# Computing the per-token expert weights on the Vector engine in the routed-expert phase, with its step counting and its planner cost

A Trainium2 kernel in raw Bass, reviewed for correctness before it was run.

## The reference

~~~python
import numpy as np
import jax
import jax.numpy as jnp
def _softmax(x, axis=-1):
    return jax.nn.softmax(x, axis=axis)
def _gelu(x):
    return jax.nn.gelu(x, approximate=True)
def _silu(x):
    return jax.nn.silu(x)
def _sigmoid(x):
    return jax.nn.sigmoid(x)
def _layernorm(x, axis=-1, eps=1e-05):
    m = jnp.mean(x, axis=axis, keepdims=True)
    v = jnp.var(x, axis=axis, keepdims=True)
    return (x - m) / jnp.sqrt(v + eps)
def _scatter_add(tgt, idx, src, axis=0):
    return tgt.at[idx].add(src)
def _segment_sum(src, seg, n):
    return jax.ops.segment_sum(src, seg, n)
kernel_name = 'mk_hybrid_d1_jaxref_r8_85aea2'
def setup_inputs(seed: int=0):
    np.random.seed(seed)
    _w = jnp.asarray
    def _L0_attn_a_setup():
        import jax, jax.numpy as jnp
        import numpy as np
        B, S, E, H = (2, 256, 256, 16)
        D = E // H
        NEG = -1e+30
        def alibi_slopes(n_heads):
            return jnp.asarray(2.0 ** (-8.0 * np.arange(1, n_heads + 1) / n_heads), dtype=jnp.float32)
        key = jax.random.key(seed)
        ks = jax.random.split(key, 5)
        sc = 0.02
        return {'x': jax.random.normal(ks[0], (B, S, E), dtype=jnp.float32), 'Wq': jax.random.normal(ks[1], (E, E), dtype=jnp.float32) * sc, 'Wk': jax.random.normal(ks[2], (E, E), dtype=jnp.float32) * sc, 'Wv': jax.random.normal(ks[3], (E, E), dtype=jnp.float32) * sc, 'Wo': jax.random.normal(ks[4], (E, E), dtype=jnp.float32) * sc, 'bo': jnp.zeros((E,), dtype=jnp.float32)}
    _L0_attn_a_in = _L0_attn_a_setup()
    def _L0_attn_b_setup():
        import jax, jax.numpy as jnp
        import numpy as np
        B, S, D_IN = (2, 256, 256)
        D_OUT, DL, H = (256, 64, 16)
        DH = D_OUT // H
        key = jax.random.key(seed)
        ks = jax.random.split(key, 20)
        g = lambda k, shp: jax.random.normal(k, shp, dtype=jnp.float32) * 0.02
        return {'x': jax.random.normal(ks[0], (B, S, D_IN), dtype=jnp.float32), 'wq_w': g(ks[1], (D_IN, D_OUT)), 'wq_b': g(ks[2], (D_OUT,)), 'wk_w': g(ks[3], (D_IN, D_OUT)), 'wk_b': g(ks[4], (D_OUT,)), 'wkl_w': g(ks[5], (D_OUT, DL)), 'wkl_b': g(ks[6], (DL,)), 'wv_w': g(ks[7], (D_IN, D_OUT)), 'wv_b': g(ks[8], (D_OUT,)), 'wvl_w': g(ks[9], (D_OUT, DL)), 'wvl_b': g(ks[10], (DL,)), 'upk_w': g(ks[11], (H, DL, DH)), 'upk_b': g(ks[12], (H, DH)), 'upv_w': g(ks[13], (H, DL, DH)), 'upv_b': g(ks[14], (H, DH)), 'wo_w': g(ks[15], (D_OUT, D_OUT)), 'wo_b': g(ks[16], (D_OUT,))}
    _L0_attn_b_in = _L0_attn_b_setup()
    def _L0_ffn_setup():
        import jax, jax.numpy as jnp
        import numpy as np
        H = 256
        E = 64
        I = 64
        SI = 64
        TOP_K = 8
        B, T = (2, 64)
        key = jax.random.key(seed)
        ks = jax.random.split(key, 8)
        s = 0.02
        return {'h': jax.random.normal(ks[0], (B, T, H), jnp.float32), 'gate_w': jax.random.normal(ks[1], (E, H), jnp.float32) * s, 'gu_w': jax.random.normal(ks[2], (E, 2 * I, H), jnp.float32) * s, 'dp_w': jax.random.normal(ks[3], (E, H, I), jnp.float32) * s, 'sh_gate_w': jax.random.normal(ks[4], (SI, H), jnp.float32) * s, 'sh_up_w': jax.random.normal(ks[5], (SI, H), jnp.float32) * s, 'sh_down_w': jax.random.normal(ks[6], (H, SI), jnp.float32) * s, 'sh_gate1_w': jax.random.normal(ks[7], (1, H), jnp.float32) * s}
    _L0_ffn_in = _L0_ffn_setup()
    _d = {'L0_attn_a_x': _L0_attn_a_in['x'], 'L0_attn_a_Wq': _L0_attn_a_in['Wq'], 'L0_attn_a_Wk': _L0_attn_a_in['Wk'], 'L0_attn_a_Wv': _L0_attn_a_in['Wv'], 'L0_attn_a_Wo': _L0_attn_a_in['Wo'], 'L0_attn_a_bo': _L0_attn_a_in['bo'], 'L0_attn_b_wq_w': _L0_attn_b_in['wq_w'], 'L0_attn_b_wq_b': _L0_attn_b_in['wq_b'], 'L0_attn_b_wk_w': _L0_attn_b_in['wk_w'], 'L0_attn_b_wk_b': _L0_attn_b_in['wk_b'], 'L0_attn_b_wkl_w': _L0_attn_b_in['wkl_w'], 'L0_attn_b_wkl_b': _L0_attn_b_in['wkl_b'], 'L0_attn_b_wv_w': _L0_attn_b_in['wv_w'], 'L0_attn_b_wv_b': _L0_attn_b_in['wv_b'], 'L0_attn_b_wvl_w': _L0_attn_b_in['wvl_w'], 'L0_attn_b_wvl_b': _L0_attn_b_in['wvl_b'], 'L0_attn_b_upk_w': _L0_attn_b_in['upk_w'], 'L0_attn_b_upk_b': _L0_attn_b_in['upk_b'], 'L0_attn_b_upv_w': _L0_attn_b_in['upv_w'], 'L0_attn_b_upv_b': _L0_attn_b_in['upv_b'], 'L0_attn_b_wo_w': _L0_attn_b_in['wo_w'], 'L0_attn_b_wo_b': _L0_attn_b_in['wo_b'], 'L0_ffn_gate_w': _L0_ffn_in['gate_w'], 'L0_ffn_gu_w': _L0_ffn_in['gu_w'], 'L0_ffn_dp_w': _L0_ffn_in['dp_w'], 'L0_ffn_sh_gate_w': _L0_ffn_in['sh_gate_w'], 'L0_ffn_sh_up_w': _L0_ffn_in['sh_up_w'], 'L0_ffn_sh_down_w': _L0_ffn_in['sh_down_w'], 'L0_ffn_sh_gate1_w': _L0_ffn_in['sh_gate1_w']}
    _x0 = _d['L0_attn_a_x']
    _d['L0_attn_a_x'] = jax.random.normal(jax.random.fold_in(jax.random.key(seed), 1), (1, 2048, 256), dtype=_x0.dtype)
    del _x0
    return _d
def reference(L0_attn_a_x, L0_attn_a_Wq, L0_attn_a_Wk, L0_attn_a_Wv, L0_attn_a_Wo, L0_attn_a_bo, L0_attn_b_wq_w, L0_attn_b_wq_b, L0_attn_b_wk_w, L0_attn_b_wk_b, L0_attn_b_wkl_w, L0_attn_b_wkl_b, L0_attn_b_wv_w, L0_attn_b_wv_b, L0_attn_b_wvl_w, L0_attn_b_wvl_b, L0_attn_b_upk_w, L0_attn_b_upk_b, L0_attn_b_upv_w, L0_attn_b_upv_b, L0_attn_b_wo_w, L0_attn_b_wo_b, L0_ffn_gate_w, L0_ffn_gu_w, L0_ffn_dp_w, L0_ffn_sh_gate_w, L0_ffn_sh_up_w, L0_ffn_sh_down_w, L0_ffn_sh_gate1_w):
    def _L0_attn_a_ref(x, Wq, Wk, Wv, Wo, bo):
        import jax, jax.numpy as jnp
        import numpy as np
        B, S, E, H = (2, 256, 256, 16)
        D = E // H
        NEG = -1e+30
        def alibi_slopes(n_heads):
            return jnp.asarray(2.0 ** (-8.0 * np.arange(1, n_heads + 1) / n_heads), dtype=jnp.float32)
        b, s, e = x.shape
        q = (x @ Wq).reshape(b, s, H, D).transpose(0, 2, 1, 3)
        k = (x @ Wk).reshape(b, s, H, D).transpose(0, 2, 1, 3)
        v = (x @ Wv).reshape(b, s, H, D).transpose(0, 2, 1, 3)
        scores = jnp.einsum('bhqd,bhkd->bhqk', q, k)
        i = jnp.arange(s)[:, None]
        j = jnp.arange(s)[None, :]
        causal = j <= i
        scores = jnp.where(causal[None, None], scores, NEG)
        bias = alibi_slopes(H)[:, None, None] * (j - i).astype(jnp.float32)
        scores = scores + bias[None]
        scores = scores / jnp.sqrt(jnp.float32(D))
        w = jax.nn.softmax(scores, axis=-1)
        ctx = jnp.einsum('bhqk,bhkd->bqhd', w, v).reshape(b, s, e)
        return ctx @ Wo + bo
    def _L0_attn_b_ref(x, wq_w, wq_b, wk_w, wk_b, wkl_w, wkl_b, wv_w, wv_b, wvl_w, wvl_b, upk_w, upk_b, upv_w, upv_b, wo_w, wo_b):
        import jax, jax.numpy as jnp
        import numpy as np
        B, S, D_IN = (2, 256, 256)
        D_OUT, DL, H = (256, 64, 16)
        DH = D_OUT // H
        b, s, _ = x.shape
        k_lat = (x @ wk_w + wk_b) @ wkl_w + wkl_b
        v_lat = (x @ wv_w + wv_b) @ wvl_w + wvl_b
        q = (x @ wq_w + wq_b).reshape(b, s, H, DH).transpose(0, 2, 1, 3)
        k = jnp.einsum('bsl,hld->bhsd', k_lat, upk_w) + upk_b[None, :, None, :]
        v = jnp.einsum('bsl,hld->bhsd', v_lat, upv_w) + upv_b[None, :, None, :]
        scores = jnp.einsum('bhqd,bhkd->bhqk', q, k) / jnp.sqrt(jnp.float32(DH))
        causal = jnp.tril(jnp.ones((s, s), dtype=bool))
        scores = jnp.where(causal[None, None], scores, -jnp.inf)
        attn = jax.nn.softmax(scores, axis=-1)
        out = jnp.einsum('bhqk,bhkd->bhqd', attn, v)
        out = out.transpose(0, 2, 1, 3).reshape(b, s, D_OUT)
        return out @ wo_w + wo_b
    def _L0_ffn_ref(h, gate_w, gu_w, dp_w, sh_gate_w, sh_up_w, sh_down_w, sh_gate1_w):
        import jax, jax.numpy as jnp
        import numpy as np
        H = 256
        E = 64
        I = 64
        SI = 64
        TOP_K = 8
        B, T = (2, 64)
        Bb, Tt, Hh = h.shape
        x = h.reshape(Bb * Tt, Hh)
        N = x.shape[0]
        logits = x @ gate_w.T
        topv, topi = jax.lax.top_k(logits, TOP_K)
        rw = jax.nn.softmax(topv.astype(jnp.float32), axis=-1).astype(x.dtype)
        W = jnp.zeros((N, E), x.dtype).at[jnp.arange(N)[:, None], topi].set(rw)
        gu = jnp.einsum('nh,eih->nei', x, gu_w)
        gate, up = (gu[..., :I], gu[..., I:])
        inter = jax.nn.silu(gate) * up
        inter_w = inter * W[:, :, None]
        out = jnp.einsum('nei,ehi->nh', inter_w, dp_w)
        sh_inter = jax.nn.silu(x @ sh_gate_w.T) * (x @ sh_up_w.T)
        sh_out = sh_inter @ sh_down_w.T
        sh_g = jax.nn.sigmoid(x @ sh_gate1_w.T)
        out = out + sh_g * sh_out
        return out.reshape(Bb, Tt, Hh)
    x = L0_attn_a_x
    x = x + _L0_attn_a_ref(_layernorm(x, axis=-1), L0_attn_a_Wq, L0_attn_a_Wk, L0_attn_a_Wv, L0_attn_a_Wo, L0_attn_a_bo)
    x = x + _L0_ffn_ref(_layernorm(x, axis=-1), L0_ffn_gate_w, L0_ffn_gu_w, L0_ffn_dp_w, L0_ffn_sh_gate_w, L0_ffn_sh_up_w, L0_ffn_sh_down_w, L0_ffn_sh_gate1_w)
    x = x + _L0_attn_b_ref(_layernorm(x, axis=-1), L0_attn_b_wq_w, L0_attn_b_wq_b, L0_attn_b_wk_w, L0_attn_b_wk_b, L0_attn_b_wkl_w, L0_attn_b_wkl_b, L0_attn_b_wv_w, L0_attn_b_wv_b, L0_attn_b_wvl_w, L0_attn_b_wvl_b, L0_attn_b_upk_w, L0_attn_b_upk_b, L0_attn_b_upv_w, L0_attn_b_upv_b, L0_attn_b_wo_w, L0_attn_b_wo_b)
    x = x + _L0_ffn_ref(_layernorm(x, axis=-1), L0_ffn_gate_w, L0_ffn_gu_w, L0_ffn_dp_w, L0_ffn_sh_gate_w, L0_ffn_sh_up_w, L0_ffn_sh_down_w, L0_ffn_sh_gate1_w)
    return x
_drawn_inputs = setup_inputs
def setup_inputs(seed=0):
    import zlib
    import numpy as np
    out = dict(_drawn_inputs(seed))
    spreads = {'L0_attn_a_bo': (0.0, 0.1)}
    factors = {'L0_attn_a_Wq': 8.0,
     'L0_attn_a_Wk': 8.0,
     'L0_attn_a_Wv': 3.762,
     'L0_attn_a_Wo': 3.757,
     'L0_attn_b_wq_w': 8.0,
     'L0_attn_b_wq_b': 8.0,
     'L0_attn_b_wk_w': 8.0,
     'L0_attn_b_wk_b': 64.0,
     'L0_attn_b_wkl_w': 8.0,
     'L0_attn_b_wkl_b': 64.0,
     'L0_attn_b_wv_w': 8.0,
     'L0_attn_b_wv_b': 8.0,
     'L0_attn_b_wvl_w': 8.0,
     'L0_attn_b_wvl_b': 8.0,
     'L0_attn_b_upk_w': 8.0,
     'L0_attn_b_upk_b': 64.0,
     'L0_attn_b_upv_w': 8.0,
     'L0_attn_b_upv_b': 22.576,
     'L0_attn_b_wo_w': 8.0,
     'L0_attn_b_wo_b': 22.024,
     'L0_ffn_gate_w': 8.0,
     'L0_ffn_gu_w': 8.0,
     'L0_ffn_dp_w': 8.0,
     'L0_ffn_sh_gate_w': 6.824,
     'L0_ffn_sh_up_w': 6.871,
     'L0_ffn_sh_down_w': 6.846,
     'L0_ffn_sh_gate1_w': 8.0}
    for name, (base, spread) in spreads.items():
        noise = np.random.default_rng([zlib.crc32(name.encode()), seed]).standard_normal(out[name].shape)
        drawn = base * np.exp(spread * noise) if base else spread * noise
        out[name] = jnp.asarray(drawn.astype(out[name].dtype))
    for name, factor in factors.items():
        out[name] = (out[name] * factor).astype(out[name].dtype)
    return out
~~~

## The kernel before

This version passed the check below.

Parts that the change does not touch are left out, as marked.

~~~python
from contextlib import ExitStack
import numpy as np
import concourse.bass as bass
from concourse import mybir
F32 = mybir.dt.float32
F32R = mybir.dt.float32r
BF16 = mybir.dt.bfloat16
F16 = mybir.dt.float16
I32 = mybir.dt.int32
U32 = mybir.dt.uint32
ALU = mybir.AluOpType
ACT = mybir.ActivationFunctionType
AX = mybir.AxisListType
P = 128
S = 2048
E = 256
T = S // P
KC = E // P
QB = 512
NB = S // QB
TPB = QB // P
H = 16
D = E // H
DL = 64
EPS = 1e-5
NEG = -1e30
VLOW = -3e38
Q_PLACES, K_PLACES = (slice(0, 2), slice(2, 3)), (slice(0, 3, 2), slice(1, 2))
TERMS = 3
HALF = P // 2
ROW_BIAS = TERMS * D
ROW_MAX = [ROW_BIAS + 2, ROW_BIAS]
GH = 4
G = H // GH
UP, DOWN = list(range(NB)), list(range(NB))[::-1]
BLOCKS = [(g, b) for g in range(G) for b in (UP if g < G - 1 else DOWN)]
NP = 3
FILL = 256
NSTAGE, NSTAGE_HEAD = (8, 6), 4
NMAX, NPV = 3, 1
NCHUNK = 6
NEXP = 64
EI = 64
TOPK = 8
GC = NEXP + 2
EW = KC * 2 * EI + E // 2
HT = T // 2
HALVES = [range(HT, T), range(HT)]
SLOTS = HT * P * TOPK
NG = SLOTS // P
NBLK = 2 * NG
NPAIR = NBLK // 2
NSHARED = T // 2
PAIRS = 2 * NPAIR
PW = 2 * P
NRING, NOUT, NBUF, NFETCH = 5, 2, 2, 3
GATHERS = 4 * NG
EQ = TOPK // 2
SIDE = 2
PIECES = HT * TOPK // EQ
W_SPLITS = [0, 9, 18, 27, 36, 47, 58, NEXP]
EARLY = 4
TEMPS_FROM = 32
LAST_LOAD = 24
SINGLE = 20
OTHER_FROM = NPAIR // 2
W_COLS = {"q": E, "k": E, "v": E, "kl": 2 * DL, "vl": DL, "upk": E, "upv": E}
W_CHUNKS = {"q": KC, "k": KC, "v": KC, "kl": KC, "vl": KC, "upk": 1, "upv": 1}
W_OFF, NWB = {}, 0
# ... lines 70 to 72 left out
NWA = W_OFF["kl"]
W_ORDER = ["q", "k", "v"]
STAGED = ["Q0", "K0", "Q1", "K1"]
PROJECT = ([("Q0", 1), ("K0", 1), ("V", 2), ("Q1", 1), ("K1", 1)],
           [("KM", 2), ("Q0", 1), ("KL", 1), ("VM", 2), ("K0", 1), ("VL", 1), ("Q1", 1), ("K1", 1), ("V", 2)])
SEQUENCE = ([("turn", 0), ("turn", 1), ("project", 0), ("turn", 2), ("project", 1), ("turn", 3), ("project", 2),
# ... lines 79 to 81 left out
EARLY_STEPS = (10, 14, 16, 17, 19, 20, 26, 30, 32, 33, 35, 36, 61, 62)
EARLY_NORM = 40
AHEAD = 2
WARM = {0: 5, 2: 10, 3: 2}
# ... lines 86 to 97 left out
def core_plan():
    SIGNAL, ROWS_BACK, LOAD, CYCLE = 45, 2600, 12000, 2.3
    WEIGHTS, TURN, CTX, PROJECT = 183, 300, 550, 1600
    HALF_LAST = TPB
# ... lines 102 to 155 left out
    def halves(start, widths):
        at_issue = start
        for hh, n in widths:
            weights = max(at_issue, began[hh])
            began[hh] = max(weights + WEIGHTS, ended[hh] + 8)
            ended[hh] = began[hh] + n / CYCLE
            at_issue = weights + 3
        return at_issue
    def whole(end):
# ... lines 165 to 214 left out
            dve = max(dve, act + 50) + 690
            max_bank_free[uses % NMAX] = dve + 50
            uses += 1
            if item[2] == KC - 1:
                contexts_at["turn", g] = dve + 50
        elif kind == "project":
            issue = pe = whole(start + PROJECT)
            dve = max(dve, pe + SIGNAL) + 690
            max_bank_free[uses % NMAX] = dve + 50
            uses += 1
            dve += 5700 * (item[1] % 2)
        elif kind == "qk":
            _, g, b, j, p, e = item
            n = width(b, j)
            issue = halves(start, [(0, n), (1, n)])
            pe = max(ended)
            free = products[e - NP] if e >= NP else 0
            act = max(act, pe + SIGNAL, free) + 170 + 2 * n * 0.832
            exp_bank_free[scored % 2] = act + 50
            scored += 1
            exps[e, p] = act + 50
            if p == 1 and j >= TPB * b:
                pool = max(pool, act + 50) + 740
                exps[e, p] = pool + 50
            if p == 1 and j == T - 1:
                scored_group[g] = pe
        elif kind == "pv":
            _, g, b, j, e = item
            n = width(b, j)
            pe = whole(start + 136 + 4 * n / CYCLE)
            issue = start + 500
            products[e] = pe + SIGNAL
            if j == TPB * (b + 1) - 1:
                act = max(act, pe + SIGNAL) + 600
                summed[g, b] = pv_bank_free = act + 50
                plan.append(("out", g, b))
    return plan
def down_set(n):
    return 0 if n < SINGLE else n % NBUF
def down_before(n):
    return max(k for k in range(n) if down_set(k) == down_set(n))
def expert_plan():
    LAND, STORED, LOADED, SIGNAL, BEHIND = 2.4, 3.2, 6.0, 0.15, 2.5
    COST = {"gather": 1.27, "turn": 0.35, "gate_up": 0.8, "down": 0.5, "index": 0.65, "table": 0.6, "fetch": 1.15,
            "store": 0.4, "silu": 0.4, "out": 0.61, "gate": 0.88, "other": 0.6, "columns": 3.4, "low": 0.75, "high": 0.95, "index_out": 0.3,
            "places": 2.2, "table_out": 0.5, "rows": 2.2, "shares": 4.0, "weights": 1.4, "combine": 0.5}
    FIRST = {"pool": 0.0, "pe": 10.0, "act": 4.5, "dve": 13.0}
    pairs = range(PAIRS)
    map_steps = [("columns", 1)] + [(part, i) for i in range(HT) for part in ("low", "high")]
    map_steps += [("index_out", 1), ("places", 1), ("table_out", 1)]
    pieces = [("shares", 0)]
    for h in range(2):
        pieces += [("rows", h)] + [("weights", i) for i in range(h * PIECES, (h + 1) * PIECES)]
    streams = [("pool", [("gather", m) for m in range(GATHERS)]),
               ("pe", [("index", i) for i in range(HT)] + [("table", 1)]),
               ("pe", [("turn", m) for m in range(2 * NG)]),
               ("pe", [("down", n) for n in pairs]),
               ("pe", [("gate_up", n) for n in pairs]),
               ("act", [("store", m) for m in range(2 * NG)]),
               ("act", [("silu", n) for n in pairs]),
               ("act", [("out", n) for n in pairs]),
               ("act", [("fetch", n) for n in pairs]),
               ("dve", [("gate", n) for n in pairs]),
               ("dve", [("other", n) for n in pairs if n >= OTHER_FROM]),
               ("dve", [("combine", n) for n in range(2 * NG)]),
               ("dve", map_steps),
               ("dve", pieces)]
    free = dict(FIRST)
    done = {}
    def needs(kind, n):
        if kind == "gather":
            if NG <= n < 2 * NG:
                yield "index_out", 1, 0.0
            elif n >= 2 * NG:
                yield "rows", 1, 0.0
                yield "out", NPAIR * (n // NG - 1) - 1, STORED
            if n >= NRING:
                yield ("turn", n - NRING, 0.0) if n < 2 * NG + NRING else ("combine", n - NRING - 2 * NG, 0.0)
        elif kind == "turn":
            yield "gather", n, LAND
            if n >= NBUF:
                yield "store", n - NBUF, 0.0
        elif kind == "index":
            yield "high", n, 0.0
        elif kind == "table":
            yield "places", 1, 0.0
        elif kind == "gate_up":
            h, j = n // NPAIR, n % NPAIR
            yield "fetch", n, 0.0
            if n >= OTHER_FROM:
                yield "other", n, 0.0
# ... lines 306 to 308 left out
        elif kind == "down":
            yield "gate", n, 0.0
            if n == SINGLE + 1 - SINGLE % 2:
                yield "table_out", 1, 0.0
            elif n:
                yield "out", down_before(n), 0.0
# ... lines 315 to 318 left out
        elif kind == "out":
# ... lines 320 to 322 left out
            if n >= LAST_LOAD + NOUT:
                yield "weights", PIECES - 1, STORED
        elif kind in ("fetch", "other"):
            if n >= NFETCH:
                yield "down", n - NFETCH, 0.0
            if 2 * n + 1 >= W_SPLITS[-2]:
                yield "weights", PIECES - 1, LOADED
                yield "out", LAST_LOAD, LOADED
            if n >= NPAIR:
                yield "table_out", 1, 0.0
        elif kind == "store":
            yield "turn", n, 0.0
            if n >= NG:
                yield "gate_up", n // 2, BEHIND
            if n >= TEMPS_FROM:
                yield "index_out", 1, 0.0
                yield "table_out", 1, 0.0
        elif kind == "gate":
            yield "silu", n, 0.0
# ... lines 342 to 345 left out
        elif kind == "low" and n >= 2:
            yield "index", n - 2, 0.0
        elif kind == "table_out":
            yield "table", 1, 0.0
        elif kind == "combine":
            yield "gather", 2 * NG + n, LAND
            yield "weights", PIECES * (n // NG + 1) - 1, 0.0
    def ready(item):
        wanted = list(needs(*item))
# ... lines 355 to 379 left out
def build(nc, A, parts="afbf"):
# ... lines 381 to 383 left out
    with ctx:
        def sem(name):
            return ctx.enter_context(nc.semaphore(name))
        def tile(name, shape, dt=F32, stack=ctx):
            return stack.enter_context(nc.sbuf_tensor(f"{name}_t", shape, dt))
        exp_banks = [ctx.enter_context(nc.psum_tensor(f"exp_banks{i}", [P, 2, QB], F32)) for i in range(2)]
        late_banks = [ctx.enter_context(nc.psum_tensor(f"late_banks{i}", [P, 2, QB], F32)) for i in range(2)]
        max_banks = [late_banks[i // 2][:, i % 2, :] for i in range(NMAX)]
        pv_banks = [late_banks[1][:, 1, :]]
        BANK = [exp_banks[0][:, 0, :], exp_banks[0][:, 1, :], exp_banks[1][:, 0, :], exp_banks[1][:, 1, :],
                *(bank[:, :] for bank in max_banks + pv_banks)]
        NBANK = len(BANK)
        x = tile("x_sb", [P, T, E])
        ident = tile("ident", [P, P])
        ones = tile("ones", [P, 1])
        steps = tile("steps", [P, TOPK])
        token_ids = tile("token_ids", [P, T])
        row_starts = tile("row_starts", [P, 1])
# ... lines 402 to 517 left out
        q_rows = nc.dram_tensor("q_rows", [E, TERMS, S], F32).ap()
        k_rows = nc.dram_tensor("k_rows", [E, TERMS, S], F32).ap()
        slope_parts = nc.dram_tensor("slope_parts", [2, H, S], F32).ap()
        one_rows = nc.dram_tensor("one_rows", [2, S], F32).ap()
        token_rows = [nc.dram_tensor(f"token_rows{f}", [S, E], F32).ap() for f in range(2)]
        expert_rows = [[nc.dram_tensor(f"expert_rows{f}{h}", [NBLK * P, E], F32).ap() for h in range(2)] for f in range(2)]
# ... lines 524 to 614 left out
        WITH_HI = ({"T", "Q0", "Q1", "K0", "K1"}, {"Q0", "Q1", "K0", "K1"})
        BY_SCALAR = {"T", "KM", "VM", "KL", "VL"}
# ... lines 617 to 639 left out
        MIDDLE = [2, 3, 0, 1]
# ... lines 641 to 662 left out
        SQ = len(sq_of)
# ... lines 664 to 669 left out
        MU = len(mu_of)
        PV = len(e_of) // 2
# ... lines 672 to 675 left out
        FRESH_LOADS, LOADS = (4, 2), (6, 4)
# ... lines 677 to 696 left out
        LAT_OF = {"VL": slice(0, DL), "KL": slice(DL, 2 * DL)}
# ... lines 698 to 715 left out
        def experts_dma(sp, f, last, store):
            def load_weights(c):
                cols = slice(W_SPLITS[c] * EW, W_SPLITS[c + 1] * EW)
                sp.dma_start(weights[:, cols], A["experts"][:, cols]).then_inc(weights_in[c], 16)
            sp.dma_start(g_raw, A["router"]).then_inc(g_in, 16)
            sp.dma_start(sh_weights, A["experts"][:, NEXP * EW:(NEXP + 1) * EW]).then_inc(shared_in, 16)
# ... lines 722 to 742 left out
            if last:
                for i, b in enumerate(MIDDLE):
                    sp.wait_ge(combined, (f * T + (i + 1) * TPB) * TOPK)
                    store(b)
        @block.sync
        def _(sp):
            def block_of(a, b):
                return a[b * QB:(b + 1) * QB, :].rearrange("(t p) e -> p t e", p=P)
            def load_bias_rows(sp):
                sp.dma_start(bias_rows[:, :, :], A["bias_rows"].rearrange("(a r) e -> a r e", a=1)
                             .broadcast_to([P, 3, E])).then_inc(bias_in, 16)
            def store(b):
                sp.dma_start(block_of(A["out"], b), x[:, b * TPB:(b + 1) * TPB, :]).then_inc(x_out, 16)
# ... lines 756 to 841 left out
        def inverse_std(pool, n, place):
            if n < len(phases):
                b = order_of[phases[n]][place]
                tiles = slice(b * TPB, (b + 1) * TPB)
                pool.wait_ge(aggr_done, n * T + (place + 1) * TPB)
                pool.tensor_scalar(var_eps[:, tiles], mean_var[:, tiles, 1], EPS, None, ALU.add).then_inc(eps_done, 1)
                pool.wait_ge(eps_done, n * NB + place + 1)
                pool.tensor_tensor(rstd[:, tiles], var_eps[:, tiles], minus_half[:, :].broadcast_to([P, TPB]), ALU.pow)\
                    .then_inc(rstd_done, 1)
        def experts_pool(pool, f):
# ... lines 852 to 867 left out
            def shared_sum(n):
                at = f * NSHARED + n
                pool.wait_ge(shared_scaled, 2 * (at + 1))
                tokens = x[:, 2 * n:2 * n + 2, :]
                pool.tensor_tensor(tokens, tokens, outs[:, n % 2, :, :], ALU.add).then_inc(shared_added, 1)
            for n in range(NSHARED):
                at = f * NSHARED + n
                pool.wait_ge(shared_up, 4 * (at + 1))
                if n >= 2:
                    pool.wait_ge(shared_down, at - 1)
                pool.tensor_tensor(inter[:, n % 2, :], ring[:, n % 2, :], ring[:, 2 + n % 2, :], ALU.mult).then_inc(shared_gated, 1)
                if n:
                    shared_sum(n - 1)
# ... lines 881 to 910 left out
        def _(pool):
# ... lines 912 to 930 left out
            def attention(kind, layer):
# ... lines 932 to 937 left out
                for i, name in enumerate(W_ORDER if layer == 0 else ()):
                    cols = slice(W_OFF[name], W_OFF[name] + W_CHUNKS[name] * W_COLS[name])
                    first = opening and i == 0
                    pool.tensor_tensor(w_hi[:, cols], w_raw[:, cols], ones[:, :].broadcast_to([P, cols.stop - cols.start]),
                                       ALU.mult).then_inc(w_high, 1)
                    if first:
                        inverse_std(pool, 0, 1)
# ... lines 945 to 971 left out
                pool.tensor_tensor(x[:, :, :], x[:, :, :], bias_rows[:, layer:layer + 1, :].broadcast_to([P, T, E]),
                                   ALU.add).then_inc(bias_added, 1)
                place = 0
                for item in plan:
# ... lines 976 to 992 left out
        def experts_act(act, f, keep_turned):
# ... lines 994 to 1021 left out
            for h in range(2):
                act.wait_ge(soft_step, 9 * f + 3 + h)
                act.activation(route[h][:, :, :], route[h][:, :, :], ACT.Exp).then_inc(route_exp, 1)
            act.wait_ge(shared_added, NSHARED * (f + 1))
            fetches, landed = {}, set()
# ... lines 1027 to 1154 left out
        def experts_pe(pe, f, turn, router):
# ... lines 1156 to 1201 left out
            def bases(h):
# ... lines 1203 to 1209 left out
                pe.matmul(misc[:, P + NEXP:2 * P], spare[:, :], ident[0:NEXP, 0:NEXP], start=True, stop=True)\
                    .then_inc(based, 1)
            def index_tile(h, i, out, first, final):
                g = HT * (2 * f + h) + i
                pe.wait_ge(hot_done, 2 * (g + 1))
# ... lines 1215 to 1510 left out
        def experts_dve(dve, f, statistics, normalise, projection):
# ... lines 1512 to 1520 left out
            def masks(h):
                tiles = slice(HALVES[h].start, HALVES[h].stop)
                dve.wait_ge(top_done, HT * (2 * f + h + 1))
                for t in HALVES[h]:
                    dve.match_replace(out=chosen[:, t, :], in_to_replace=top[:, t, :], in_values=logits[:, t, 0:NEXP],
                                      imm_value=VLOW).then_inc(replaced, 1)
# ... lines 1527 to 1529 left out
            def exponents():
                dve.wait_ge(top_done, HT * (2 * f + 2))
                for h in range(2):
                    tiles = slice(HALVES[h].start, HALVES[h].stop)
                    dve.tensor_tensor(route[h][:, :, :], logits[:, tiles, 0:NEXP],
                                      top[:, tiles, 0:1].broadcast_to([P, HT, NEXP]), ALU.subtract).then_inc(soft_step, 1)
            def counted(h):
                step = 5 * (2 * f + h)
                dve.wait_ge(tallied, 2 * f + h + 1)
                dve.tensor_copy(tally[:, :], map_banks(h)[2][0:NEXP, 0:P]).then_inc(count_step, 1)
                dve.wait_ge(count_step, step + 1)
                dve.tensor_scalar(full[:, :], steps[0:NEXP, :], tally[:, 0:1], None, ALU.is_lt).then_inc(count_step, 1)
                dve.wait_ge(count_step, step + 2)
                dve.tensor_reduce(blocks_col[:, :], full[:, :], AX.X, ALU.add).then_inc(count_step, 1)
                dve.wait_ge(count_step, step + 3)
                dve.tensor_scalar(block_rows[:, :], ones32[0:NEXP, :], blocks_col[:, 0:1], float(P), ALU.mult, ALU.mult)\
                    .then_inc(count_step, 1)
                dve.wait_ge(count_step, step + 4)
                dve.tensor_tensor(spare[:, :], tally[:, :], block_rows[:, :], ALU.subtract).then_inc(count_step, 1)
            def column_keys(h):
                tiles = slice(HALVES[h].start, HALVES[h].stop)
                dve.wait_ge(based, 2 * f + h + 1)
                dve.wait_ge(mask_done, 2 * f + h + 1)
                dve.scalar_tensor_tensor(out=col_keys[:, :, :], in0=map_banks(h)[0].rearrange("p (t e) -> p t e", t=HT),
                                         scalar=1.0, in1=mask16[:, tiles, :], op0=ALU.add, op1=ALU.mult).then_inc(keys_done, 1)
            def columns(h):
                dve.wait_ge(keys_done, 4 * f + 2 * h + 1)
                for i in range(HT):
                    dve.max(col_top[:, i, :], col_keys[:, i, :]).then_inc(col_done, 1)
                step = 5 * (2 * f + h)
                dve.wait_ge(col_done, HT * (2 * f + h + 1))
                dve.tensor_scalar(col_int[:, 0, :], col_top[:, :, :].rearrange("p t k -> p (t k)"), -1.0, None, ALU.add)\
                    .then_inc(col_step, 1)
                dve.wait_ge(col_step, step + 1)
                dve.tensor_single_scalar(col_int[:, 1, :], col_int[:, 0, :], 7, op=ALU.arith_shift_right).then_inc(col_step, 1)
                dve.tensor_single_scalar(col_int[:, 2, :], col_int[:, 0, :], P - 1, op=ALU.bitwise_and).then_inc(col_step, 1)
                dve.wait_ge(col_step, step + 2)
                dve.tensor_copy(col_split[:, 0, :, :].rearrange("p t k -> p (t k)"), col_int[:, 1, :]).then_inc(col_step, 1)
                dve.wait_ge(col_step, step + 3)
                dve.tensor_copy(col_split[:, 1, :, :].rearrange("p t k -> p (t k)"), col_int[:, 2, :]).then_inc(col_step, 1)
                dve.wait_ge(col_step, step + 5)
            def one_hots(h, i, part):
                n, at = (NEXP, P) if part == 0 else (P, 0)
                every = [P, TOPK // SIDE, n, SIDE]
                return dve.tensor_tensor(hot[i % 2][:, :, at:at + n, :],
                                         columns16[:, 0:n, :].rearrange("p (o c) j -> p o c j", o=1).broadcast_to(every),
                                         col_split[:, part, i, :].rearrange("p (k o j) -> p k o j", o=1, j=SIDE)
                                         .broadcast_to(every), ALU.is_equal)
            def low_hots(h, i):
                g = HT * (2 * f + h) + i
# ... lines 1580 to 1582 left out
            def high_hots(h, i):
                g, t = HT * (2 * f + h) + i, HALVES[h][i]
                high = hot[i % 2][:, :, P:P + NEXP, :]
                one_hots(h, i, 0).then_inc(hot_step, 1)
                dve.wait_ge(hot_step, g + 1)
                dve.tensor_scalar(high, high, token_ids[:, t:t + 1], None, ALU.mult).then_inc(hot_done, 1)
            def block_table(h, sums):
                step = 8 * (2 * f + h)
                dve.tensor_scalar(past[:, 0, :], sums[:, 0:NEXP], row_starts[:, 0:1], None, ALU.is_le).then_inc(place_step, 1)
                dve.wait_ge(place_step, step + 1)
                dve.tensor_reduce(places[:, 0:1], past[:, 0, :], AX.X, ALU.add).then_inc(place_step, 1)
                dve.tensor_tensor(past[:, 1, :], sums[:, NEXP:2 * NEXP], past[:, 0, :], ALU.mult).then_inc(place_step, 1)
                dve.wait_ge(place_step, step + 3)
                dve.tensor_reduce(places[:, 1:2], past[:, 1, :], AX.X, ALU.add).then_inc(place_step, 1)
                dve.tensor_scalar(places[:, 0:1], places[:, 0:1], float(NEXP - 1), float(EW), ALU.min, ALU.mult)\
                    .then_inc(place_step, 1)
                dve.wait_ge(place_step, step + 4)
                dve.tensor_scalar(places[:, 1:2], places[:, 1:2], row_starts[:, 0:1], float(SLOTS), ALU.add, ALU.min)\
                    .then_inc(place_step, 1)
                for c in range(2):
                    dve.wait_ge(place_step, step + 5 + c)
                    dve.tensor_scalar(diagonal[:, c, :], ident[:, :], places[:, c:c + 1], None, ALU.mult).then_inc(place_step, 1)
            def table_out(h, bank):
                dve.wait_ge(placed, 2 * f + h + 1)
                dve.tensor_copy(table[h], bank[32 * h:32 * h + 1, 0:2 * P]).then_inc(table_ready, 1)
            def place_keys(h):
                tiles = slice(HALVES[h].start, HALVES[h].stop)
                dve.scalar_tensor_tensor(out=row_keys[h][:, :, :], in0=map_banks(h)[1].rearrange("p (t e) -> p t e", t=HT),
                                         scalar=1.0, in1=mask16[:, tiles, :], op0=ALU.add, op1=ALU.mult).then_inc(keys_done, 1)
            def rows(h):
                tiles = slice(HALVES[h].start, HALVES[h].stop)
                dve.wait_ge(keys_done, 4 * f + 2 * h + 2)
                for i, t in enumerate(HALVES[h]):
                    dve.max(row_top[:, t, :], row_keys[h][:, i, :]).then_inc(row_done, 1)
                dve.wait_ge(row_done, HT * (2 * f + h + 1))
                dve.tensor_scalar(rows_of[:, tiles, :], row_top[:, tiles, :], -1.0, None, ALU.add).then_inc(rows_ready, 1)
            def gates():
                dve.wait_ge(route_exp, 3 * f + 1)
                dve.tensor_scalar(gate1[:, :], gate1[:, :], 1.0, None, ALU.add).then_inc(soft_step, 1)
                dve.wait_ge(soft_step, 9 * f + 1)
                dve.reciprocal(gate1_inv[:, :], gate1[:, :]).then_inc(soft_step, 1)
            def shares():
                dve.wait_ge(route_exp, 3 * f + 3)
                for h in range(2):
                    tiles = slice(HALVES[h].start, HALVES[h].stop)
                    dve.tensor_tensor(route[h][:, :, :], route[h][:, :, :], mask16[:, tiles, :], ALU.mult).then_inc(soft_step, 1)
                for h in range(2):
                    tiles = slice(HALVES[h].start, HALVES[h].stop)
                    dve.wait_ge(soft_step, 9 * f + 5 + h)
                    dve.tensor_reduce(route_sum[:, tiles], route[h][:, :, :], AX.X, ALU.add).then_inc(soft_step, 1)
                dve.wait_ge(soft_step, 9 * f + 8)
                dve.reciprocal(route_inv[:, :], route_sum[:, :]).then_inc(soft_step, 1)
                dve.wait_ge(soft_step, 9 * f + 9)
            logits_of(0)
            logits_of(1)
            dve.wait_ge(logits_out, NB * f + 2)
            top_experts(0)
            normalise(("ab"[f], f), BLOCKS[-1][1])
            masks(0)
            logits_of(2)
            logits_of(3)
            dve.wait_ge(logits_out, NB * (f + 1))
            gates()
            dve.wait_ge(consts_set, 4)
            dve.wait_ge(map_set, 9 * (f + 1))
            counted(0)
            top_experts(1)
            masks(1)
            exponents()
            column_keys(0)
            columns(0)
            for i in range(HT):
                low_hots(0, i)
                high_hots(0, i)
                if i == HT // 2:
                    counted(1)
            dve.wait_ge(indexed, HT * (2 * f + 1))
            dve.tensor_copy(index[0][:, :], map_banks(0)[2][:, 2 * P:2 * P + NEXP]).then_inc(index_ready, 1)
            block_table(0, map_banks(0)[2][:, P:2 * P])
            place_keys(0)
            table_out(0, map_banks(0)[2])
            column_keys(1)
            place_keys(1)
            dve.tensor_copy(bounds[:, :], map_banks(1)[2][:, P:2 * P]).then_inc(bounds_ready, 1)
            STEPS = 6 * PIECES + 2
            def weights_of(i):
                h, first = i // PIECES, i % PIECES * EQ
                at, half = first // TOPK, slice(first % TOPK, first % TOPK + EQ)
                t = HALVES[h][at]
                step = STEPS * f + 3 * i + h
                if i:
                    dve.wait_ge(weight_step, step)
                dve.tensor_tensor(equal[:, :, :], row_keys[h][:, at:at + 1, :].broadcast_to([P, EQ, NEXP]),
                                  row_top[:, t, half].rearrange("p (k o) -> p k o", o=1).broadcast_to([P, EQ, NEXP]),
                                  ALU.is_equal).then_inc(weight_step, 1)
                dve.wait_ge(weight_step, step + 1)
                dve.tensor_tensor(equal[:, :, :], equal[:, :, :], route[h][:, at:at + 1, :].broadcast_to([P, EQ, NEXP]), ALU.mult)\
                    .then_inc(weight_step, 1)
                dve.wait_ge(weight_step, step + 2)
                dve.tensor_reduce(weight8[:, t, half], equal[:, :, :], AX.X, ALU.add).then_inc(weight_step, 1)
                if i % PIECES == PIECES - 1:
                    tiles = slice(HALVES[h].start, HALVES[h].stop)
                    dve.wait_ge(weight_step, step + 3)
                    dve.tensor_tensor(weight8[:, tiles, :], weight8[:, tiles, :],
                                      route_inv[:, tiles].rearrange("p (t o) -> p t o", o=1).broadcast_to([P, HT, TOPK]), ALU.mult)\
                        .then_inc(weight_step, 1)
                    dve.wait_ge(weight_step, step + 4)
                    dve.sem_inc(weights_done, 1)
            others = {}
            for kind, n in vector_plan:
                if kind == "columns":
                    columns(n)
                elif kind == "low":
                    low_hots(1, n)
                elif kind == "high":
                    high_hots(1, n)
                elif kind == "index_out":
                    dve.wait_ge(indexed, 2 * HT * (f + 1))
                    dve.tensor_copy(index[1][:, :], BANK[2][:, 0:NEXP]).then_inc(index_ready, 1)
                elif kind == "places":
                    dve.wait_ge(bounds_ready, f + 1)
                    block_table(1, bounds)
                elif kind == "table_out":
                    table_out(1, BANK[3])
                elif kind == "rows":
                    rows(n)
                elif kind == "shares":
                    shares()
                elif kind == "other":
                    h, j = half_of(n)
                    if n == OTHER_FROM:
                        for sem_in in weights_in:
                            dve.wait_ge(sem_in, 16 * (f + 1))
                    if j == 0:
                        dve.wait_ge(table_ready, 2 * f + h + 1)
                    if j % 2 == 0:
                        _, experts = nc.values_load_multi_w_load_instructions(
                            table[h][:, 2 * j:2 * j + 4], engines=(mybir.EngineType.DVE,), min_val=0,
                            max_val=NEXP * EW - EW, skip_runtime_bounds_check_because="clamped where the table is made")
                        others[n], others[n + 1] = experts[1], experts[3]
                    dve.wait_ge(down_done, f * PAIRS + n - NFETCH + 1)
                    dve.tensor_copy(fetched[:, n % NFETCH, 1, :], weights[:, bass.ds(others[n], EW)]).then_inc(fetch_other, 1)
                elif kind == "gate":
                    at = f * PAIRS + n
                    dve.wait_ge(silu_done, at + 1)
                    if n >= 2:
                        dve.wait_ge(down_done, at - 1)
                    elif n == 0:
                        dve.wait_ge(shared_down, NSHARED * (f + 1))
                    up = gate_up_bank(n)[EI:P, :]
                    for side in range(2):
                        dve.tensor_tensor(inter[side * EI:(side + 1) * EI, n % 2, :], up, silu[0:EI, n % 2, :], ALU.mult)\
                            .then_inc(gated, 1)
                elif kind == "weights":
                    weights_of(n)
                elif kind == "combine":
                    h, t, k = n // NG, HALVES[n // NG][n % NG // TOPK], n % TOPK
                    slot, m = (2 * NG + n) % NRING, 2 * NG + n
                    dve.wait_ge(ring_in[slot], 16 * (ring_base(f, slot) + ring_uses(m) + 1))
# ... lines 1742 to 1749 left out
                    if k:
                        dve.wait_ge(combined, f * 2 * NG + n)
                    dve.scalar_tensor_tensor(out=x[:, t, :], in0=ring[:, slot, :], scalar=weight8[:, t, k:k + 1],
                                             in1=x[:, t, :], op0=ALU.mult, op1=ALU.add).then_inc(combined, 1)
                    if n % (TPB * TOPK) == TPB * TOPK - 1:
                        dve.wait_ge(combined, f * 2 * NG + n + 1)
                        statistics(phase, t // TPB)
# ... lines 1757 to 1762 left out
        def _(dve):
# ... lines 1764 to 1772 left out
            def normalise(phase, b):
                n = norm_of.get(phase, -1) + 1
                if n < len(phases):
                    dve.wait_ge(rstd_done, n * NB + order_of[phases[n]].index(b) + 1)
                    xn = xn_route if phases[n][0] == "f" else xn_project
                    for t in range(b * TPB, (b + 1) * TPB):
                        dve.tensor_scalar(xn[:, t, :], x[:, t, :], mean_var[:, t, 0:1], rstd[:, t:t + 1],
                                          ALU.subtract, ALU.mult).then_inc(xn_done, 1)
            def low_part(u, hi_no, lo, hi, bias=None, rows=slice(0, P)):
                dve.wait_ge(hi_done, hi_no + 1)
# ... lines 1783 to 1785 left out
                else:
                    dve.scalar_tensor_tensor(out=lo, in0=bank, scalar=bias, in1=hi.bitcast(F32),
                                             op0=ALU.add, op1=ALU.subtract).then_inc(bank_free, 1)
            def project_steps(layer):
                for step, place in SEQUENCE[layer]:
                    if step == "turn":
                        u, n = unit_of[layer, "T", place], hi_of[layer, "T", place]
                        for k in range(KC if layer == 0 else 0):
# ... lines 1794 to 1796 left out
                    for name, _ in PROJECT[layer]:
# ... lines 1798 to 1802 left out
                        elif name == "V":
                            dve.wait_ge(bias_in, 16 * (layer + 1))
                            for pair in range(2):
                                dve.wait_ge(product, u + pair + 1)
                                for t in range(2):
# ... lines 1808 to 1812 left out
                                    else:
                                        op = dve.tensor_tensor(dst, bank, bias_rows[:, 2, :].rearrange("p (h d) -> p h d", h=H),
                                                               ALU.add)
                                op.then_inc(bank_free, 1)
                                yield
            def attention(kind, layer, projection):
# ... lines 1819 to 1826 left out
                for item in plan:
                    if item[0] == "max":
# ... lines 1829 to 1832 left out
                        if bn not in begun:
                            begun.add(bn)
                            if bn >= NB:
                                before = max(n for n in range(bn) if BLOCKS[n % len(BLOCKS)][1] == b)
# ... lines 1837 to 1852 left out
                        if number == len(bank_items(b)) - 1:
# ... lines 1854 to 1859 left out
                            dve.tensor_reduce(neg_max[:, slot, :, :].rearrange("q h (u l) -> q h u l", l=2), rows,
                                              AX.X, ALU.max, negate=True).then_inc(neg_done, 1)
                    elif item[0] == "turn":
                        _, g, b = item
# ... lines 1864 to 1873 left out
                    elif item[0] == "ctx":
# ... lines 1875 to 1885 left out
                        dve.tensor_tensor(out.rearrange("p t (h d) -> p t h d", h=GH),
                                          bank[:, :, 0:D].rearrange("p (t h) d -> p t h d", h=GH),
                                          inv.broadcast_to([P, TPB, GH, D]), ALU.mult).then_inc(max_free, 1)
                        if (g, b) == BLOCKS[-1]:
                            dve.wait_ge(max_free, layer * MU + mu_of["project", TPB - 1] + 1)
# ... lines 1891 to 1929 left out
_INPUTS = ("x", "w_a", "w_a_post", "w_b", "w_b_post", "bias_cols", "bias_rows", "slopes", "router", "experts")
# ... lines 1931 to 1959 left out
def kernel(**inputs):
# ... lines 1961 to 1965 left out
    for name in _INPUTS:
        array = np.ascontiguousarray(laid[name])
        arrays[f"in_{name}"] = array
        aps[name] = nc.dram_tensor(f"in_{name}", array.shape, mybir.dt.from_np(array.dtype), kind="ExternalInput").ap()
    aps["out"] = nc.dram_tensor("result", (S, E), F32, kind="ExternalOutput").ap()
# ... lines 1971 to 1974 left out
~~~

## The change

For each token and each of its eight chosen experts, the code picks the softmax share of the expert whose row key equals the chosen row. The compare, the multiply by `route` and the sum over 64 experts are now one `scalar_tensor_tensor` with an `accum_out` into one column of `weight8`. It replaces three dependent batched instructions and their waits for each group of four. The planner's cost for one piece drops from 1.4 to 0.9, and the `weight_step` arithmetic is recounted for one increment per expert slot.

~~~diff
--- before.py
+++ after.py
@@ -256,9 +256,9 @@
 def expert_plan():
     LAND, STORED, LOADED, SIGNAL, BEHIND = 2.4, 3.2, 6.0, 0.15, 2.5
     COST = {"gather": 1.27, "turn": 0.35, "gate_up": 0.8, "down": 0.5, "index": 0.65, "table": 0.6, "fetch": 1.15,
             "store": 0.4, "silu": 0.4, "out": 0.61, "gate": 0.88, "other": 0.6, "columns": 3.4, "low": 0.75, "high": 0.95, "index_out": 0.3,
-            "places": 2.2, "table_out": 0.5, "rows": 2.2, "shares": 4.0, "weights": 1.4, "combine": 0.5}
+            "places": 2.2, "table_out": 0.5, "rows": 2.2, "shares": 4.0, "weights": 0.9, "combine": 0.5}
     FIRST = {"pool": 0.0, "pe": 10.0, "act": 4.5, "dve": 13.0}
     pairs = range(PAIRS)
     map_steps = [("columns", 1)] + [(part, i) for i in range(HT) for part in ("low", "high")]
     map_steps += [("index_out", 1), ("places", 1), ("table_out", 1)]
@@ -1663,31 +1663,24 @@
             table_out(0, map_banks(0)[2])
             column_keys(1)
             place_keys(1)
             dve.tensor_copy(bounds[:, :], map_banks(1)[2][:, P:2 * P]).then_inc(bounds_ready, 1)
-            STEPS = 6 * PIECES + 2
+            STEPS = 2 * HT * TOPK + 2
             def weights_of(i):
                 h, first = i // PIECES, i % PIECES * EQ
-                at, half = first // TOPK, slice(first % TOPK, first % TOPK + EQ)
-                t = HALVES[h][at]
-                step = STEPS * f + 3 * i + h
-                if i:
-                    dve.wait_ge(weight_step, step)
-                dve.tensor_tensor(equal[:, :, :], row_keys[h][:, at:at + 1, :].broadcast_to([P, EQ, NEXP]),
-                                  row_top[:, t, half].rearrange("p (k o) -> p k o", o=1).broadcast_to([P, EQ, NEXP]),
-                                  ALU.is_equal).then_inc(weight_step, 1)
-                dve.wait_ge(weight_step, step + 1)
-                dve.tensor_tensor(equal[:, :, :], equal[:, :, :], route[h][:, at:at + 1, :].broadcast_to([P, EQ, NEXP]), ALU.mult)\
-                    .then_inc(weight_step, 1)
-                dve.wait_ge(weight_step, step + 2)
-                dve.tensor_reduce(weight8[:, t, half], equal[:, :, :], AX.X, ALU.add).then_inc(weight_step, 1)
+                at, t = first // TOPK, HALVES[h][first // TOPK]
+                for k in range(first % TOPK, first % TOPK + EQ):
+                    dve.scalar_tensor_tensor(out=equal[:, k % EQ, :], in0=row_keys[h][:, at, :], scalar=row_top[:, t, k:k + 1],
+                                             in1=route[h][:, at, :], op0=ALU.is_equal, op1=ALU.mult,
+                                             accum_out=weight8[:, t, k:k + 1]).then_inc(weight_step, 1)
                 if i % PIECES == PIECES - 1:
                     tiles = slice(HALVES[h].start, HALVES[h].stop)
-                    dve.wait_ge(weight_step, step + 3)
+                    step = STEPS * f + (h + 1) * HT * TOPK + h
+                    dve.wait_ge(weight_step, step)
                     dve.tensor_tensor(weight8[:, tiles, :], weight8[:, tiles, :],
                                       route_inv[:, tiles].rearrange("p (t o) -> p t o", o=1).broadcast_to([P, HT, TOPK]), ALU.mult)\
                         .then_inc(weight_step, 1)
-                    dve.wait_ge(weight_step, step + 4)
+                    dve.wait_ge(weight_step, step + 1)
                     dve.sem_inc(weights_done, 1)
             others = {}
             for kind, n in vector_plan:
                 if kind == "columns":
~~~

## The check

The check is the build for the chip, then a run in the instruction-level simulator with its race detector on. The run must end, and the outputs must be finite and agree with the reference within bounds. The ways it can end:

A. it passes
B. a data race: two accesses to the same memory (SBUF, PSUM or DRAM) that nothing orders, a PSUM bank conflict among them
C. a semaphore race: a wait that different increments can meet, or an increment or clear that is not ordered with a wait and can change what the wait sees
D. deadlock or hang: instructions wait on each other for ever, whether the build finds the cycle, the simulator stops, or the run times out
E. NaN or inf turns up in an output or on the way
F. wrong values: finite, but they differ from the reference by more than the check allows
G. a read of memory that was never written or still holds another tile's data, or an access out of bounds
H. the build refuses the kernel: no space, an operand or instruction that the hardware rules do not allow, or a check of the builder such as low-precision accumulation
I. the chip stops the program with an error

## The review, before the run

**Scratch `equal`, the least trusted place.** Each instruction writes `equal[:, k % EQ, :]`, and nothing reads it any more. With `EQ = 4`, every piece writes slots 0 to 3 again. The old `dve.wait_ge(weight_step, step)` before each piece is gone. Instruction j and instruction j+4 therefore write the same bytes with no semaphore between them.

Both writers are on the Vector queue, which the Trainium skill's PSUM page calls strict FIFO. The hazard the skill measures on one engine is read-after-write, and no read of `equal` remains. The old wait covered a real reader, the `tensor_reduce`. A detector that demands a semaphore even for write-after-write on one engine would report this pair. That is the main way to fail.

**Inputs of the fused instruction.**
- `row_keys[h]`: `rows` waits `keys_done >= 4f+2h+2`. The increments come in the order column(0), place(0), column(1), place(1), so this covers the right `place_keys`.
- `row_top`: `rows` waits `row_done >= HT*(2f+h+1)` before returning, so every `dve.max` of the half has finished.
- `route` and `route_inv`: `shares` ends with `wait_ge(soft_step, 9f+9)`. Increments are gates 2, exponents 2, masks 2, sums 2 and reciprocal 1, nine in all.
- The stream `pieces` keeps shares, rows(h) and weights of h in that order whatever the costs.

**Semaphore counts.**
- `HT*TOPK = 64` and `PIECES = 16`, so each half makes 64 increments plus one for the multiply. Two halves give 130, which equals `STEPS`.
- For h=0 the multiply waits 130f+64, then 130f+65.
- For h=1 it waits 130f+129, then 130f+130.
- All increments come from one queue, and each wait equals the full count issued so far. No partial or ambiguous wait is left.

**`weight8`.** Each accumulator writes a separate column `k:k+1`. The in-place multiply waits for all 64 first, and `combine` follows the wait on `step + 1`. For f=1, the f=0 readers are retired by the `combined` waits before `statistics`.

**Reuse of `row_keys[0]` and `route[0]`.** `dve.sem_inc(weights_done, 1)` still follows the wait on the multiply, hence on every read in that half. A weight load that waits on it is as safe as before.

**Indices and shapes.** `first` runs 0 to 60 in fours, `at = first // 8` covers 0 to 7, and k covers 0–3 then 4–7. Inputs and output are `[P, 64]`, and the scalar and accumulator are `[P, 1]`. All operands are used over all 128 partitions, so the two-input quadrant hang does not arise.

**Numerics.** The chosen keys are positive and distinct, because each is a row position plus one; masked entries are zero. Exactly one expert matches, so the sum has one nonzero term. The result is right if the accumulator adds the result of `op1`. If it folded with `op1` itself, here `mult`, the weights would be zero. Addition is the natural reading, but no visible line confirms it. The former `tensor_reduce` wrote the same `weight8`, so its dtype gives no new low-precision concern.

**Builder.** `scalar_tensor_tensor` with a `[P, 1]` pointer scalar is already used in `combine`. `accum_out` is new. The skill's Vector page describes ops with an accumulator output in general; acceptance on this op rests on the builder.

**Plan change.** The cost 0.9 can reorder the Vector, PE and Scalar streams. The order comes from a list simulation that honours `needs`, and the semaphore waits remain in the code. A deadlock would need a dependency missing from `needs`; none appears in the visible part.

Closed: uninitialised reads, since `equal` is write-only and `weight8` is written in full before use. Open: the unordered rewrite of `equal`, and the accumulator's operation.

Chances: A 57%, B 25%, C 1%, D 3%, E 1%, F 6%, G 1%, H 5%, I 1%.
Forecast: A.

## The result

The version failed with a data race.

~~~text
RaceCondition: Single-core race (core 0)
WRITE(equal_t) without proper synchronization with prior op WRITE(equal_t) which is DVE instruction #962, but this WRITE is only synchronized with DVE instructions through #961.
Prior Instruction I-32935 : DVE TensorScalarPtr out=[dt.float32@equal_t_set:[[256, 128], [1, 64]], dt.float32@row_top_t_set+64:[[128, 128], [1, 1]]] in=[dt.float32@row_keys0_t_set:[[512, 128], [1, 64]], dt.float32@row_top_t_set+64:[[128, 128], [1, 1]], dt.float32@route0_t_set:[[512, 128], [1, 64]]] op0=AluOpType.is_equal reverse0=False op1=AluOpType.mult reverse1=False apply_transpose=False is_tensor_scalar_addr=False is_scalar_tensor_tensor=True is_tensor_tensor_scan=False negate_second_output=False  update:S[weight_step]++1
Current Instruction I-32949 : DVE TensorScalarPtr out=[dt.float32@equal_t_set:[[256, 128], [1, 64]], dt.float32@row_top_t_set+68:[[128, 128], [1, 1]]] in=[dt.float32@row_keys0_t_set:[[512, 128], [1, 64]], dt.float32@row_top_t_set+68:[[128, 128], [1, 1]], dt.float32@route0_t_set:[[512, 128], [1, 64]]] op0=AluOpType.is_equal reverse0=False op1=AluOpType.mult reverse1=False apply_transpose=False is_tensor_scalar_addr=False is_scalar_tensor_tensor=True is_tensor_tensor_scan=False negate_second_output=False  update:S[weight_step]++1
~~~

## The repair

A later version passed the same check. Against the failing version:

~~~diff
--- before.py
+++ after.py
@@ -1662,19 +1662,24 @@
             place_keys(0)
             table_out(0, map_banks(0)[2])
             column_keys(1)
             place_keys(1)
             dve.tensor_copy(bounds[:, :], map_banks(1)[2][:, P:2 * P]).then_inc(bounds_ready, 1)
             STEPS = 2 * HT * TOPK + 2
             def weights_of(i):
                 h, first = i // PIECES, i % PIECES * EQ
                 at, t = first // TOPK, HALVES[h][first // TOPK]
+                if first == 0:
+                    dve.wait_ge(rows_ready, 2 * f + h + 1)
                 for k in range(first % TOPK, first % TOPK + EQ):
+                    number = STEPS * f + i * EQ + k % EQ + h
+                    if number >= EQ:
+                        dve.wait_ge(weight_step, number - EQ + 1)
                     dve.scalar_tensor_tensor(out=equal[:, k % EQ, :], in0=row_keys[h][:, at, :], scalar=row_top[:, t, k:k + 1],
                                              in1=route[h][:, at, :], op0=ALU.is_equal, op1=ALU.mult,
                                              accum_out=weight8[:, t, k:k + 1]).then_inc(weight_step, 1)
                 if i % PIECES == PIECES - 1:
                     tiles = slice(HALVES[h].start, HALVES[h].stop)
                     step = STEPS * f + (h + 1) * HT * TOPK + h
                     dve.wait_ge(weight_step, step)
                     dve.tensor_tensor(weight8[:, tiles, :], weight8[:, tiles, :],
                                       route_inv[:, tiles].rearrange("p (t o) -> p t o", o=1).broadcast_to([P, HT, TOPK]), ALU.mult)\
~~~

## Why

The fault is a write-after-write on the scratch tile `equal` with no semaphore between the two writers. The line that writes it is `out=equal[:, k % EQ, :]`. With `EQ = 4` there are four slots of 64 columns, and every piece writes all four again.

The message can be placed exactly within a half. The instructions read `row_keys0` and `route0` with no offset, so h = 0 and `at = 0`. The scalar lies at offset 64, and `HALVES[0]` starts at tile 8 with eight columns per tile, so `t` is 8 and k is 0. That is piece 0.

The current instruction has offset 68, so k is 4 and `first` is 4. That is piece 1. Both have `k % EQ` equal to 0, and both print `equal_t_set` with no offset. They write the same 64 columns on all 128 partitions.

In the version before, `if i:` and `dve.wait_ge(weight_step, step)` stood ahead of the first write of each later piece. They covered all three increments of the piece before it. The change removed them. The new `weights_of` waits on `weight_step` only when `i % PIECES == PIECES - 1`, so each half issues all 64 fused writes over four slots before its first such wait.

The waits that piece 1 inherits reach only "through #961", and the prior writer is #962. The detector does not count issue order on one engine as ordering for this pair.

The repair that removes the report is `number = STEPS * f + i * EQ + k % EQ + h` with `dve.wait_ge(weight_step, number - EQ + 1)`. For piece 1, k = 4 and f = 0, `number` is 4 and the wait is for 1, which is the increment of the first fused instruction.

After the multiply of half 0, the first fused instruction of half 1 has number 65 and waits for 62. The last writer of slot 0 in half 0 made increment 61, so it is covered. Every wait asks for at most the increments already issued, so it cannot hang. The guard `number >= EQ` skips only the first four writes of f = 0.

This establishes a real order. No printed line reads `equal` any more, so the results do not depend on that order as far as the listing shows. For the values, the waits satisfy the check rather than correct a number.

The other added line, `dve.wait_ge(rows_ready, 2 * f + h + 1)`, does not address the reported pair. The message shows that `weight8[:, t, k:k+1]` occupies the same bytes as `row_top[:, t, k:k+1]`, since both print as `row_top_t_set+64`. The `tensor_scalar` in `rows` reads `row_top`, and the accumulator then writes over it. The old code reached its write of `weight8` only after two `weight_step` waits; the new code had none there. No run shows the repair without this line, so whether the check needed it is not settled.

The planner cost 0.9, the new `STEPS`, the final multiply's waits and the use of `accum_out` are unchanged in the version that passed. None of them is the fault. That pass also shows that the builder accepts `accum_out` here and that the values agree with the reference.

The evidence does not settle what #961 is.

## On a chip

Harm on a chip is not shown. The Trainium skill's page "VectorE: DVE Perf Modes" measures stale data for a read after a write on that engine without a semaphore, and gives no measurement for a write after a write. Since no printed line reads `equal`, even a wrong order of those two writes would leave the output unchanged as far as the code shows.

## The review in hindsight

The review named the cause and the pair, "Instruction j and instruction j+4 therefore write the same bytes with no semaphore between them", and called it the least trusted place. It gave B 25% and still forecast A.

The sentence "The old wait covered a real reader, the `tensor_reduce`." is true, but the same wait also ordered the writes of one piece before those of the next. The step that went wrong is the weighing: the missing reader and the FIFO queue bear on whether the values can be hurt. They do not settle whether the race detector accepts the pair, and the detector is part of the check. The review wrote that a detector demanding a semaphore would report it, then weighed that as the less likely case with no ground that concerns the detector.

The code gave the count before any run: four slots, 64 writes in each half, and no `weight_step` wait until the last piece of the half. The printed rest of `experts_dve` puts semaphore waits between dependent instructions on this one queue, so issue order alone was not being relied on there.

The counts of 64, 65, 129 and 130 were right. So was leaving the accumulator as a lesser risk, since the repaired version passes with it. The overlap of `weight8` with `row_top` could not be seen from the lines printed.

## What to carry to other kernels

When several instructions are fused into one, a scratch output may lose its last reader, but it is still written. Count its slots against its writes, and find the semaphore wait or explicit drain between each write and the next one to the same slot, even when both run on the Vector queue: this race detector reported such a pair here. When a change deletes a wait, list every pair of accesses it ordered, including write after write, and not just the read it seemed to protect.
